# A change to a kernel

A Trainium2 kernel in Tile for eight cores. Each change is traced through the code before it is run; then its result is given, and at the end why.

## The inputs

From the reference program:

~~~python
kernel_name = 'mk_xattn_seq_d2_seqx_r2_c9be3d'
~~~

The reference program's inputs, by name, type and shape, before any split over the cores:

~~~text
x: bfloat16 [8, 100, 512]
ctx_1024: bfloat16 [8, 722, 512]
L0_xattn_wq: bfloat16 [512, 512]
L0_xattn_bq: bfloat16 [512]
L0_xattn_wk: bfloat16 [512, 512]
L0_xattn_bk: bfloat16 [512]
L0_xattn_wv: bfloat16 [512, 512]
L0_xattn_bv: bfloat16 [512]
L0_xattn_wo: bfloat16 [512, 512]
L0_xattn_bo: bfloat16 [512]
L0_xattn_ln1_g: bfloat16 [512]
L0_xattn_ln1_b: bfloat16 [512]
L0_xattn_ln2_g: bfloat16 [512]
L0_xattn_ln2_b: bfloat16 [512]
L0_xattn_w1: bfloat16 [512, 2048]
L0_xattn_b1: bfloat16 [2048]
L0_xattn_w2: bfloat16 [2048, 512]
L0_xattn_b2: bfloat16 [512]
L1_xattn_Wq: bfloat16 [512, 1024]
L1_xattn_Wk: bfloat16 [512, 1024]
L1_xattn_Wv: bfloat16 [512, 1024]
L1_xattn_Wfc: bfloat16 [1024, 512]
L1_xattn_gamma: bfloat16 [512]
L1_xattn_beta: bfloat16 [512]
~~~

## The kernel

This version passes the check below.

~~~python
from concourse import mybir
BF = mybir.dt.bfloat16
F32 = mybir.dt.float32
ACT = mybir.ActivationFunctionType
OP = mybir.AluOpType
AX = mybir.AxisListType
ENG = mybir.EngineType
SQ, SK, E = 100, 722, 512
SKP = 768
KT = 6
KN = [128] * 5 + [82]
TABLE = "natural_log_exp_and_others"
def input_shard_spec():
    b = ("core_a", "core_b", "hbm")
    return {"x": (b, None, None), "ctx_1024": (b, None, None)}
def kernel(tc, ins, outs):
    nc = tc.nc
    from contextlib import ExitStack
    with ExitStack() as es:
        cst = es.enter_context(tc.sbuf_pool(name="cst", bufs=1))
        wk_ = es.enter_context(tc.sbuf_pool(name="work", bufs=3))
        ps1 = es.enter_context(tc.psum_pool(name="ps1", bufs=2))
        psS = es.enter_context(tc.psum_pool(name="psS", bufs=4))
        es.enter_context(tc.manual_schedule(engines={ENG.PE, ENG.Activation, ENG.DVE}))
        def T(shape, dt, name):
            return cst.tile(shape, dt, name=name)
        def P1T():
            return ps1.tile([128, 2, 512], F32, name="p1")
        def S(shape=(128, 512), dt=F32):
            return psS.tile(list(shape), dt, name="s")
        craw = T([128, KT, E], BF, "craw")
        xs = T([128, E], BF, "xs")
        ctx = ins["ctx_1024"]
        for t in range(2):
            nc.sync.dma_start(out=craw[:, t, :], in_=ctx[0, t * 128 : t * 128 + 128, :])
        def wtile(key, kt, n):
            return T([128, kt, n], BF, "w_" + key), ins[key][:, :].rearrange("(k p) n -> p k n", p=128)
        wk, wk_d = wtile("L0_xattn_wk", 4, 512)
        wq, wq_d = wtile("L0_xattn_wq", 4, 512)
        wv, wv_d = wtile("L0_xattn_wv", 4, 512)
        wo, wo_d = wtile("L0_xattn_wo", 4, 512)
        w1, w1_d = wtile("L0_xattn_w1", 4, 2048)
        w2, w2_d = wtile("L0_xattn_w2", 16, 512)
        Wk = [T([128, 4, 512], BF, f"Wk{i}") for i in range(2)]
        Wk_d = ins["L1_xattn_Wk"][:, :].rearrange("(k p) n -> p k n", p=128)
        Wq, Wq_d = wtile("L1_xattn_Wq", 4, 1024)
        Wv, Wv_d = wtile("L1_xattn_Wv", 4, 1024)
        Wf, Wf_d = wtile("L1_xattn_Wfc", 8, 512)
        nc.sync.dma_start(out=Wv[:, :, 0:512], in_=Wv_d[:, :, 0:512])
        nc.sync.dma_start(out=craw[:, 2:5, :], in_=ctx[0, 256:640, :].rearrange("(t p) d -> p t d", p=128))
        nc.sync.dma_start(out=craw[:82, 5, :], in_=ctx[0, 640:722, :])
        nc.sync.dma_start(out=xs[:SQ, :], in_=ins["x"][0, :, :])
        nc.sync.dma_start(out=Wk[0][:], in_=Wk_d[:, :, 0:512])
        nc.sync.dma_start(out=wk[:], in_=wk_d)
        nc.sync.dma_start(out=wq[:], in_=wq_d)
        nc.sync.dma_start(out=wv[:], in_=wv_d)
        nc.sync.dma_start(out=Wk[1][:], in_=Wk_d[:, :, 512:1024])
        nc.sync.dma_start(out=Wv[:, :, 512:1024], in_=Wv_d[:, :, 512:1024])
        nc.sync.dma_start(out=wo[:], in_=wo_d)
        nc.sync.dma_start(out=w1[:], in_=w1_d)
        nc.sync.dma_start(out=w2[:], in_=w2_d)
        nc.sync.dma_start(out=Wq[:], in_=Wq_d)
        nc.sync.dma_start(out=Wf[:], in_=Wf_d)
        prmA = T([16, 128], BF, "prmA")
        prmB = T([24, 128], BF, "prmB")
        for i, nme in enumerate(["ln1_g", "ln1_b", "bk", "bq"]):
            nc.scalar.dma_start(out=prmA[4 * i : 4 * i + 4, :], in_=ins["L0_xattn_" + nme][:].rearrange("(a b) -> a b", b=128))
        nc.scalar.preload_act_table_set(TABLE)
        ident = T([128, 128], BF, "ident")
        nc.gpsimd.memset(ident[:], 0.0)
        nc.gpsimd.affine_select(
            out=ident[:], in_=ident[:], compare_op=OP.not_equal, fill=1.0, base=0, pattern=[[-1, 128]], channel_multiplier=1
        )
        ones = T([1, 128], BF, "ones")
        nc.gpsimd.memset(ones[:], 1.0)
        eps_t = {}
        for e in (1e-5, 1e-6):
            t = T([128, 1], F32, "eps%d" % len(eps_t))
            nc.gpsimd.memset(t[:], e)
            eps_t[e] = t
        mv = T([128, KT + 1, 2], F32, "mv")
        nc.gpsimd.memset(mv[:], 1.0)
        def bload(key):
            t = T([128, E], BF, "b_" + key)
            nc.gpsimd.dma_start(out=t[:], in_=ins[key][:].partition_broadcast(128))
            return t
        bvB = bload("L0_xattn_bv")
        for i, (nme, r0, nr) in enumerate([("ln2_g", 0, 4), ("ln2_b", 4, 4), ("b1", 8, 16)]):
            nc.gpsimd.dma_start(out=prmB[r0 : r0 + nr, :], in_=ins["L0_xattn_" + nme][:].rearrange("(a b) -> a b", b=128))
        K0T = T([128, 4, SKP], BF, "K0T")
        Q0T = T([128, 4, SQ], BF, "Q0T")
        V0 = T([128, KT, 16, 33], BF, "V0")
        K1T = T([128, 8, SKP], BF, "K1T")
        V1 = T([128, KT, 16, 65], BF, "V1")
        Q1T = T([128, 8, SQ], BF, "Q1T")
        nc.gpsimd.memset(K0T[:, :, SK:SKP], 0.0)
        nc.gpsimd.memset(K1T[:, :, SK:SKP], 0.0)
        nc.gpsimd.memset(V0[:, :, :, 32:33], 1.0)
        nc.gpsimd.memset(V1[:, :, :, 64:65], 1.0)
        sel0 = T([128, 128], BF, "sel0")
        nc.gpsimd.memset(sel0[:], 0.0)
        sel1 = T([128, 128], BF, "sel1")
        nc.gpsimd.memset(sel1[:], 0.0)
        for r in range(4):
            nc.gpsimd.memset(sel0[32 * r : 32 * r + 1, :], 1.0)
        for r in range(2):
            nc.gpsimd.memset(sel1[64 * r : 64 * r + 1, :], 1.0)
        NM = 4
        ms = []
        for i in range(NM):
            m = T([128, 128], BF, f"m{i}")
            nc.gpsimd.memset(m[:], 0.0)
            ms.append(m)
        NP = 3
        pTs = []
        for i in range(NP):
            p = T([128, 2, KT, 128], BF, f"pT{i}")
            nc.gpsimd.memset(p[:, :, :, SQ:128], 0.0)
            pTs.append(p)
        rows = T([1, 2, E], BF, "rows")
        nc.gpsimd.dma_start(out=rows[:, 0, :], in_=ins["L0_xattn_bo"][:].unsqueeze(0))
        b2B = bload("L0_xattn_b2")
        gaB = bload("L1_xattn_gamma")
        beB = bload("L1_xattn_beta")
        def rstd_of(out, var, eps):
            nc.scalar.activation(out, var, ACT.Ln, bias=eps_t[eps][: var.shape[0], :])
            nc.scalar.activation(out, out, ACT.Exp, scale=-0.5)
        st = T([128, KT + 1, 6], F32, "st")
        rs = T([128, KT + 1, 1], F32, "rs")
        cn = T([128, KT, E], BF, "cn")
        xn = T([128, E], BF, "xn")
        cT = T([128, 4, SK], BF, "cT")
        nT = T([128, 4, SK], BF, "nT")
        def ln_stats(i, src, n):
            nc.vector.bn_stats(st[:n, i, :], src)
            nc.vector.bn_aggr(mv[:n, i, :], st[:n, i, :])
        def ln_apply(i, dst, src, n):
            nc.vector.tensor_scalar(dst, src, mv[:n, i, 0:1], rs[:n, i, :], OP.subtract, OP.mult)
        HK = [(0, 384), (384, 338)]
        def raw_tr(t):
            n = KN[t]
            ps = S((128, 4, 128), BF)
            for d in range(4):
                nc.tensor.transpose(ps[:, d, :n], craw[:n, t, d * 128 : (d + 1) * 128], ident[:n, :n])
            nc.scalar.copy(cT[:, :, t * 128 : t * 128 + n], ps[:, :, :n])
        def ln_tr(hf, d, eng):
            k0, kw = HK[hf]
            ps = S((128, 384), BF)
            for t in range(3 * hf, 3 * hf + 3):
                n = KN[t]
                nc.tensor.transpose(
                    ps[:, t * 128 - k0 : t * 128 - k0 + n], cn[:n, t, d * 128 : (d + 1) * 128], ident[:n, :n]
                )
            if eng == 0:
                nc.vector.tensor_scalar(nT[:, d, k0 : k0 + kw], ps[:, :kw], G1[:, d : d + 1], B1[:, d : d + 1], OP.mult, OP.add)
            else:
                nc.scalar.activation(
                    nT[:, d, k0 : k0 + kw], ps[:, :kw], ACT.Identity, bias=B1[:, d : d + 1], scale=G1[:, d : d + 1]
                )
        def transp4(dst, src, scale=None, bias=None):
            ps = S((128, 4, 128), BF)
            for d in range(4):
                nc.tensor.transpose(ps[:, d, :SQ], src[:SQ, d * 128 : (d + 1) * 128], ident[:SQ, :SQ])
            if scale is None:
                nc.vector.tensor_copy(dst[:], ps[:, :, :SQ])
            else:
                for d in range(4):
                    nc.vector.tensor_scalar(
                        dst[:, d, :], ps[:, d, :SQ], scale[:, d : d + 1], bias[:, d : d + 1], OP.mult, OP.add
                    )
        def kproj(ps, j, w, src, hf):
            for d in range(4):
                nc.tensor.matmul(
                    ps, w[:, d, j * 128 : (j + 1) * 128], src[:, d, hf * 361 : hf * 361 + 361], start=d == 0, stop=d == 3
                )
        def k1_full(j):
            ps = P1T()
            for hf in range(2):
                kproj(ps[:, hf, :361], j % 4, Wk[j // 4], cT, hf)
            nc.scalar.copy(K1T[:, j, 0:SK].rearrange("p (h k) -> p h k", h=2), ps[:, :, :361])
        def k1_half(j, hf):
            ps = S()
            kproj(ps[:, :361], j % 4, Wk[j // 4], cT, hf)
            nc.scalar.copy(K1T[:, j, hf * 361 : hf * 361 + 361], ps[:, :361])
        def k0_half(j, hf):
            ps = S()
            kproj(ps[:, :361], j, wk, nT, hf)
            nc.scalar.activation(K0T[:, j, hf * 361 : hf * 361 + 361], ps[:, :361], ACT.Identity, bias=BK[:, j : j + 1])
        def v1_half(t, hf):
            n = KN[t]
            ps = S()
            for d in range(4):
                nc.tensor.matmul(
                    ps[:n, :], cT[:, d, t * 128 : t * 128 + n], Wv[:, d, hf * 512 : hf * 512 + 512], start=d == 0, stop=d == 3
                )
            nc.scalar.copy(V1[:n, t, hf * 8 : hf * 8 + 8, 0:64], ps[:n, :].rearrange("p (h e) -> p h e", e=64))
        def v0_one(t, _):
            n = KN[t]
            ps = S()
            for d in range(4):
                nc.tensor.matmul(ps[:n, :], nT[:, d, t * 128 : t * 128 + n], wv[:, d, :], start=d == 0, stop=d == 3)
            nc.vector.tensor_tensor(
                V0[:n, t, :, 0:32],
                ps[:n, :].rearrange("p (h e) -> p h e", e=32),
                bvB[:n, :].rearrange("p (h e) -> p h e", e=32),
                OP.add,
            )
        def q_proj(dst, w, src, g, bias):
            ps = S((128, 4, 128), F32)
            for j in range(4):
                for d in range(4):
                    nc.tensor.matmul(
                        ps[:, j, :SQ], w[:, d, (g + j) * 128 : (g + j + 1) * 128], src[:, d, :], start=d == 0, stop=d == 3
                    )
            if bias is None:
                nc.vector.tensor_copy(dst[:, g : g + 4, :], ps[:, :, :SQ])
            else:
                nc.vector.tensor_tensor(
                    dst[:, g : g + 4, :], ps[:, :, :SQ], bias.unsqueeze(2).to_broadcast([128, 4, SQ]), OP.add
                )
        fill = []
        def filler(k=1):
            for _ in range(k):
                if fill:
                    f, a, b = fill.pop(0)
                    f(a, b)
        warm = T([128, 512], BF, "warm")
        nc.vector.memset(warm[:], 0.0)
        wps = S()
        for i in range(7):
            nc.tensor.matmul(wps[:], warm[:, 0:128], warm[:])
        for t in range(2):
            ln_stats(t, craw[:, t, :], 128)
            raw_tr(t)
        v1_half(0, 0)
        v1_half(1, 0)
        for t in range(2, 5):
            ln_stats(t, craw[:, t, :], 128)
            if t == 2:
                rstd_of(rs[:, 0:3, 0], mv[:, 0:3, 1], 1e-5)
            raw_tr(t)
        v1_half(2, 0)
        for t in range(3):
            ln_apply(t, cn[:, t, :], craw[:, t, :], 128)
        ln_stats(5, craw[:82, 5, :], 82)
        raw_tr(5)
        v1_half(3, 0)
        v1_half(4, 0)
        ln_stats(6, xs[:SQ, :], SQ)
        pA_ps = S((128, 16), BF)
        nc.tensor.transpose(pA_ps[:, :16], prmA[:16, :], ident[:16, :16])
        PA = T([128, 16], F32, "PA")
        nc.vector.tensor_copy(PA[:], pA_ps[:, :16])
        G1, B1, BK, BQ = [PA[:, 4 * i : 4 * i + 4] for i in range(4)]
        rstd_of(rs[:, 3:7, 0], mv[:, 3:7, 1], 1e-5)
        for t in range(3, 6):
            ln_apply(t, cn[: KN[t], t, :], craw[: KN[t], t, :], KN[t])
        ln_apply(6, xn[:SQ, :], xs[:SQ, :], SQ)
        v1_half(5, 0)
        for d in range(4):
            ln_tr(0, d, d % 2)
        k1_full(0)
        for d in range(4):
            ln_tr(1, d, d % 2)
        xnT = T([128, 4, SQ], BF, "xnT")
        transp4(xnT, xn, G1, B1)
        k1_full(1)
        k0_half(0, 0)
        k0_half(0, 1)
        q_proj(Q0T, wq, xnT, 0, BQ)
        k1_full(2)
        OT0 = T([128, 4, SQ], BF, "OT0")
        OT1 = T([128, 8, SQ], BF, "OT1")
        class Attn:
            def __init__(self, L):
                self.L = L
                self.QT, self.KT_, self.V, self.OT = (Q0T, K0T, V0, OT0) if L == 0 else (Q1T, K1T, V1, OT1)
                self.dh = 32 if L == 0 else 64
                self.R = 4 if L == 0 else 2
                self.sel = sel0 if L == 0 else sel1
                self.scale = 1.0 / 32**0.5 if L == 0 else 1.0 / 8.0
                self.copy = nc.scalar.copy if L else nc.vector.tensor_copy
                self.mT = {}
                self.oq = None
                self.ready = None
            def loc(self, p, k):
                h = 2 * p + k
                return h // self.R, (h % self.R) * self.dh
            def p1(self, p, k):
                j, a = self.loc(p, k)
                m = ms[p % NM]
                tl = P1T()
                for hf in range(2):
                    yield nc.tensor.matmul(
                        tl[:SQ, hf, :361],
                        self.QT[a : a + self.dh, j, :],
                        self.KT_[a : a + self.dh, j, hf * 361 : hf * 361 + 361],
                    )
                nc.vector.tensor_reduce(m[:SQ, a : a + 1], tl[:SQ, :, :361], AX.XY, OP.max, negate=True)
            def mt(self, p):
                m = ms[p % NM]
                ps = S((128, 128), BF)
                nc.tensor.transpose(ps[:, :SQ], m[:SQ, :], ident[:SQ, :SQ])
                mT = wk_.tile([128, SQ], BF, name="mT")
                self.copy(mT[:], ps[:, :SQ])
                self.mT[p] = mT
            def p2(self, p, k, h, s=None):
                j, a = self.loc(p, k)
                dh = self.dh
                if s is None:
                    s = S()
                for i in range(3):
                    kt = 3 * h + i
                    yield nc.tensor.matmul(
                        s[:, i * SQ : (i + 1) * SQ],
                        self.KT_[a : a + dh, j, kt * 128 : kt * 128 + 128],
                        self.QT[a : a + dh, j, :],
                        start=i == 0,
                        stop=False,
                    )
                yield nc.tensor.matmul(
                    s[:, : 3 * SQ],
                    self.sel[a : a + dh, :],
                    self.mT[p][a : a + dh, :].unsqueeze(1).to_broadcast([dh, 3, SQ]),
                    start=False,
                    stop=True,
                )
                nc.scalar.activation(
                    pTs[p % NP][:, k, 3 * h : 3 * h + 3, :SQ],
                    s[:, : 3 * SQ].rearrange("p (k q) -> p k q", q=SQ),
                    ACT.Exp,
                    scale=self.scale,
                )
            def av(self, p):
                dh = self.dh
                w = dh + 1
                o = S((128, 2, w))
                for k in range(2):
                    h = 2 * p + k
                    for kt in range(KT):
                        n = KN[kt]
                        nc.tensor.matmul(
                            o[:, k, :], pTs[p % NP][:n, k, kt, :], self.V[:n, kt, h, :], start=kt == 0, stop=kt == KT - 1
                        )
                pg = 1 if self.L else 2
                if p % pg == 0:
                    self.oq = wk_.tile([128, 2 * pg, dh], BF, name=f"oq{self.L}")
                c = 2 * (p % pg)
                ri = wk_.tile([128, 2], F32, name="ri")
                nc.vector.reciprocal(ri[:SQ, :], o[:SQ, :, dh])
                nc.vector.tensor_tensor(
                    self.oq[:SQ, c : c + 2, :], o[:SQ, :, 0:dh], ri[:SQ, :].unsqueeze(2).to_broadcast([SQ, 2, dh]), OP.mult
                )
                if p % pg == pg - 1:
                    self.ready = (p // pg, self.oq)
            def fin(self):
                if self.ready is None:
                    return
                j, oq = self.ready
                self.ready = None
                ps = S((128, 128), BF)
                nc.tensor.transpose(ps[:, :SQ], oq[:SQ].rearrange("p h e -> p (h e)"), ident[:SQ, :SQ])
                self.copy(self.OT[:, j, :], ps[:, :SQ])
        def inter(*gens):
            gens = [g for g in gens if g is not None]
            while gens:
                for g in list(gens):
                    try:
                        next(g)
                    except StopIteration:
                        gens.remove(g)
        fill += [(k0_half, 1, 0), (k0_half, 1, 1)] + [(v0_one, t, 0) for t in range(3)]
        fill += [(k0_half, 2, 0), (k0_half, 2, 1)] + [(v0_one, t, 0) for t in range(3, 6)]
        fill += [(k0_half, 3, 0), (k0_half, 3, 1)]
        fill += [(k1_half, j, hf) for j in range(3, 8) for hf in range(2)]
        fill += [(v1_half, t, 1) for t in range(KT)]
        A = Attn(0)
        lag = 3
        NF0 = [(1, 1), (1, 2), (1, 1), (1, 2), (1, 1), (1, 1), (1, 1), (1, 1), (1, 0), (1, 0), (1, 0), (0, 0)]
        for b in range(8 + lag + 1):
            has1, c, d = b < 8, b - lag, b - lag - 1
            has2 = 0 <= c < 8
            inter(
                A.p1(b, 0) if has1 else None,
                A.p2(c, 0, 0) if has2 else None,
                A.p2(c, 1, 0) if has2 else None,
            )
            if 0 <= b - 1 < 8:
                A.mt(b - 1)
            A.fin()
            filler(NF0[b][0])
            inter(
                A.p1(b, 1) if has1 else None,
                A.p2(c, 0, 1) if has2 else None,
                A.p2(c, 1, 1) if has2 else None,
            )
            if 0 <= d < 8:
                A.av(d)
            filler(NF0[b][1])
        psx = P1T()
        psx = psx[:, 0, :]
        nc.tensor.matmul(psx[:SQ, :], ident[:SQ, :SQ], xs[:SQ, :], start=True, stop=False)
        nc.tensor.matmul(psx[:SQ, :], ones[0:1, :SQ], rows[0:1, 0, :], start=False, stop=False)
        for j in range(3):
            nc.tensor.matmul(psx[:SQ, :], OT0[:, j, :], wo[:, j, :], start=False, stop=False)
        A.fin()
        filler(1)
        nc.tensor.matmul(psx[:SQ, :], OT0[:, 3, :], wo[:, 3, :], start=False, stop=True)
        PB = T([128, 24], F32, "PB")
        st2 = T([128, 6], F32, "st2")
        mv2 = T([128, 2], F32, "mv2")
        rs2 = T([128, 1], F32, "rs2")
        yn = T([128, E], BF, "yn")
        nc.vector.bn_stats(st2[:SQ, :], psx[:SQ, :])
        nc.vector.bn_aggr(mv2[:SQ, :], st2[:SQ, :])
        rstd_of(rs2[:SQ, :], mv2[:SQ, 1:2], 1e-5)
        pB_ps = S((128, 24), BF)
        nc.tensor.transpose(pB_ps[:, :24], prmB[:24, :], ident[:24, :24])
        nc.vector.tensor_copy(PB[:], pB_ps[:, :24])
        filler(3)
        G2, B2, BH = PB[:, 0:4], PB[:, 4:8], PB[:, 8:24]
        nc.vector.tensor_scalar(yn[:SQ, :], psx[:SQ, :], mv2[:SQ, 0:1], rs2[:SQ, :], OP.subtract, OP.mult)
        ynT = T([128, 4, SQ], BF, "ynT")
        nc.scalar.preload_act_table(ACT.Gelu)
        transp4(ynT, yn, G2, B2)
        x1b = T([128, E], F32, "x1b")
        nc.vector.tensor_tensor(x1b[:SQ, :], psx[:SQ, :], b2B[:SQ, :], OP.add)
        hT = T([128, 16, SQ], BF, "hT")
        for g in range(4):
            ps = S((128, 4, 128))
            for j in range(4):
                i = 4 * g + j
                for d in range(4):
                    nc.tensor.matmul(
                        ps[:, j, :SQ], w1[:, d, i * 128 : (i + 1) * 128], ynT[:, d, :], start=d == 0, stop=d == 3
                    )
            for j in range(4):
                i = 4 * g + j
                nc.scalar.activation(hT[:, i, :], ps[:, j, :SQ], ACT.Gelu, bias=BH[:, i : i + 1])
        ps = S()
        for i in range(16):
            nc.tensor.matmul(ps[:SQ, :], hT[:, i, :], w2[:, i, :], start=i == 0, stop=i == 15)
        nc.scalar.preload_act_table_set(TABLE)
        x2 = T([128, E], F32, "x2")
        x2h = T([128, E], BF, "x2h")
        x2l = T([128, E], BF, "x2l")
        nc.vector.tensor_tensor(x2h[:SQ, :], ps[:SQ, :], x1b[:SQ, :], OP.add)
        x2T = T([128, 4, SQ], BF, "x2T")
        filler(2)
        transp4(x2T, x2h)
        nc.vector.tensor_tensor(x2[:SQ, :], ps[:SQ, :], x1b[:SQ, :], OP.add)
        nc.gpsimd.tensor_tensor(x2l[:SQ, :], x2[:SQ, :], x2h[:SQ, :], OP.subtract)
        q_proj(Q1T, Wq, x2T, 0, None)
        q_proj(Q1T, Wq, x2T, 4, None)
        A = Attn(1)
        lag = 2
        NF1 = [(1, 1), (1, 1), (1, 0)]
        while len(fill) > 5:
            filler(1)
        for b in range(8):
            c, d = b - lag, b - lag - 1
            has2 = c >= 0
            inter(A.p1(b, 0), A.p2(c, 1, 0) if has2 else None)
            if b < 3:
                filler(NF1[b][0])
            if b >= 1:
                A.mt(b - 1)
            A.fin()
            if d >= 0:
                A.av(d)
            inter(A.p1(b, 1), A.p2(c, 0, 0) if has2 else None)
            if has2:
                inter(A.p2(c, 0, 1), A.p2(c, 1, 1))
            if b < 3:
                filler(NF1[b][1])
        psz = P1T()
        psz = psz[:, 0, :]
        def fc(j):
            nc.tensor.matmul(psz[:SQ, :], OT1[:, j, :], Wf[:, j, :], start=False, stop=j == 7)
        inter(A.p2(6, 0, 0), A.p2(6, 1, 0))
        A.mt(7)
        A.fin()
        A.av(5)
        nc.tensor.matmul(psz[:SQ, :], ident[:SQ, :SQ], x2h[:SQ, :], start=True, stop=False)
        inter(A.p2(6, 0, 1), A.p2(6, 1, 1))
        nc.tensor.matmul(psz[:SQ, :], ident[:SQ, :SQ], x2l[:SQ, :], start=False, stop=False)
        for j in range(3):
            fc(j)
        inter(A.p2(7, 0, 0), A.p2(7, 1, 0))
        A.fin()
        tl = P1T()
        inter(A.p2(7, 0, 1, tl[:, 0, :]), A.p2(7, 1, 1, tl[:, 1, :]))
        A.av(6)
        fc(3)
        fc(4)
        A.fin()
        A.av(7)
        fc(5)
        fc(6)
        A.fin()
        fc(7)
        st3 = T([128, 6], F32, "st3")
        mv3 = T([128, 2], F32, "mv3")
        rs3 = T([128, 1], F32, "rs3")
        nc.vector.bn_stats(st3[:SQ, :], psz[:SQ, :])
        nc.vector.bn_aggr(mv3[:SQ, :], st3[:SQ, :])
        rstd_of(rs3[:SQ, :], mv3[:SQ, 1:2], 1e-6)
        zn = T([128, E], F32, "zn")
        nc.vector.scalar_tensor_tensor(zn[:SQ, :], psz[:SQ, :], mv3[:SQ, 0:1], gaB[:SQ, :], OP.subtract, OP.mult)
        mine = T([128, E], BF, "mine")
        nc.vector.scalar_tensor_tensor(mine[:SQ, :], zn[:SQ, :], rs3[:SQ, :], beB[:SQ, :], OP.mult, OP.add)
        every = T([128, 8, E], BF, "every")
        with tc.collective(replica_groups=[list(range(8))], shared_outs=[every[:SQ]], sems=1) as cc:
            (recv,) = cc.sems
            inc = cc.remote_dma_broadcast_einops(every[:SQ], mine[:SQ, :], remote_sem=recv, repeat="R p f -> S p R f")
            cc.wait_inc(recv, inc, acquire=[every[:SQ]])
        nc.sync.dma_start(out=outs[0][:, :, :].rearrange("r p f -> p r f"), in_=every[:SQ])
~~~

## The check

Each version is built for the chip and then run in the instruction-level simulator with its race detector on. The run must end, and the outputs must be finite and agree with the reference within bounds. A version can fail by a data race, a semaphore race, a deadlock, NaN or inf, wrong values, a read of memory that it has not written, or a refusal by the build. The simulator fills memory that was never written with NaN and refuses most reads of bytes that still belong to an earlier tile. Tile gives a tile its slot at its first write; tiles of one tag take their slots in the order in which the code first writes them, while other ready work may be reordered; a deadlock over slots is found when the kernel is built. The race detector takes semaphore waits and drains, with what follows from them, as order. Queue order serves between TensorE's matmuls and transposes, except in the row-tile case below; on another engine it does not order a compute instruction's write after an earlier compute instruction's read, whatever the distance. It also counts as data races, when nothing orders them, two engines on one PSUM bank and 32-partition quadrant, reads included; two matmuls from different row tiles of one tiling mode into one bank and quadrant; and two Pool instructions in which different Q7 cores both read or both write the same 16 partitions, the cores being counted from each operand's start partition. A wait on an engine's compute instruction covers its earlier compute instructions. Most reads of SBUF or PSUM bytes last written under another tensor's name are refused, padding included.

## Change 1, to the kernel above

~~~diff
--- before.py
+++ after.py
@@ -31,8 +31,10 @@
         craw = T([128, KT, E], BF, "craw")
         xs = T([128, E], BF, "xs")
         ctx = ins["ctx_1024"]
-        for t in range(2):
-            nc.sync.dma_start(out=craw[:, t, :], in_=ctx[0, t * 128 : t * 128 + 128, :])
+        nc.sync.dma_start(out=craw[:, 0, :], in_=ctx[0, 0:128, :])
+        nc.scalar.dma_start(out=craw[:, 1, :], in_=ctx[0, 128:256, :])
+        nc.scalar.dma_start(out=craw[:, 2, :], in_=ctx[0, 256:384, :])
+        nc.scalar.dma_start(out=craw[:, 3:5, :], in_=ctx[0, 384:640, :].rearrange("(t p) d -> p t d", p=128))
         def wtile(key, kt, n):
             return T([128, kt, n], BF, "w_" + key), ins[key][:, :].rearrange("(k p) n -> p k n", p=128)
         wk, wk_d = wtile("L0_xattn_wk", 4, 512)
@@ -46,8 +48,8 @@
         Wq, Wq_d = wtile("L1_xattn_Wq", 4, 1024)
         Wv, Wv_d = wtile("L1_xattn_Wv", 4, 1024)
         Wf, Wf_d = wtile("L1_xattn_Wfc", 8, 512)
-        nc.sync.dma_start(out=Wv[:, :, 0:512], in_=Wv_d[:, :, 0:512])
-        nc.sync.dma_start(out=craw[:, 2:5, :], in_=ctx[0, 256:640, :].rearrange("(t p) d -> p t d", p=128))
+        for i in range(2):
+            nc.sync.dma_start(out=Wv[:, 2 * i : 2 * i + 2, 0:512], in_=Wv_d[:, 2 * i : 2 * i + 2, 0:512])
         nc.sync.dma_start(out=craw[:82, 5, :], in_=ctx[0, 640:722, :])
         nc.sync.dma_start(out=xs[:SQ, :], in_=ins["x"][0, :, :])
         nc.sync.dma_start(out=Wk[0][:], in_=Wk_d[:, :, 0:512])
@@ -63,8 +65,6 @@
         nc.sync.dma_start(out=Wf[:], in_=Wf_d)
         prmA = T([16, 128], BF, "prmA")
         prmB = T([24, 128], BF, "prmB")
-        for i, nme in enumerate(["ln1_g", "ln1_b", "bk", "bq"]):
-            nc.scalar.dma_start(out=prmA[4 * i : 4 * i + 4, :], in_=ins["L0_xattn_" + nme][:].rearrange("(a b) -> a b", b=128))
         nc.scalar.preload_act_table_set(TABLE)
         ident = T([128, 128], BF, "ident")
         nc.gpsimd.memset(ident[:], 0.0)
@@ -80,6 +80,8 @@
             eps_t[e] = t
         mv = T([128, KT + 1, 2], F32, "mv")
         nc.gpsimd.memset(mv[:], 1.0)
+        for i, nme in enumerate(["ln1_g", "ln1_b", "bk", "bq"]):
+            nc.gpsimd.dma_start(out=prmA[4 * i : 4 * i + 4, :], in_=ins["L0_xattn_" + nme][:].rearrange("(a b) -> a b", b=128))
         def bload(key):
             t = T([128, E], BF, "b_" + key)
             nc.gpsimd.dma_start(out=t[:], in_=ins[key][:].partition_broadcast(128))
@@ -142,7 +144,7 @@
             ps = S((128, 4, 128), BF)
             for d in range(4):
                 nc.tensor.transpose(ps[:, d, :n], craw[:n, t, d * 128 : (d + 1) * 128], ident[:n, :n])
-            nc.scalar.copy(cT[:, :, t * 128 : t * 128 + n], ps[:, :, :n])
+            (nc.vector.tensor_copy if t < 2 else nc.scalar.copy)(cT[:, :, t * 128 : t * 128 + n], ps[:, :, :n])
         def ln_tr(hf, d, eng):
             k0, kw = HK[hf]
             ps = S((128, 384), BF)
@@ -227,25 +229,26 @@
         warm = T([128, 512], BF, "warm")
         nc.vector.memset(warm[:], 0.0)
         wps = S()
-        for i in range(7):
+        for i in range(5):
             nc.tensor.matmul(wps[:], warm[:, 0:128], warm[:])
-        for t in range(2):
+        raw_tr(0)
+        raw_tr(1)
+        for t in range(3):
             ln_stats(t, craw[:, t, :], 128)
-            raw_tr(t)
         v1_half(0, 0)
         v1_half(1, 0)
-        for t in range(2, 5):
-            ln_stats(t, craw[:, t, :], 128)
-            if t == 2:
-                rstd_of(rs[:, 0:3, 0], mv[:, 0:3, 1], 1e-5)
-            raw_tr(t)
+        raw_tr(2)
+        raw_tr(3)
         v1_half(2, 0)
+        rstd_of(rs[:, 0:3, 0], mv[:, 0:3, 1], 1e-5)
+        raw_tr(4)
+        v1_half(3, 0)
+        raw_tr(5)
+        v1_half(4, 0)
         for t in range(3):
             ln_apply(t, cn[:, t, :], craw[:, t, :], 128)
-        ln_stats(5, craw[:82, 5, :], 82)
-        raw_tr(5)
-        v1_half(3, 0)
-        v1_half(4, 0)
+        for t in range(3, 6):
+            ln_stats(t, craw[: KN[t], t, :], KN[t])
         ln_stats(6, xs[:SQ, :], SQ)
         pA_ps = S((128, 16), BF)
         nc.tensor.transpose(pA_ps[:, :16], prmA[:16, :], ident[:16, :16])
@@ -369,33 +372,28 @@
                         next(g)
                     except StopIteration:
                         gens.remove(g)
-        fill += [(k0_half, 1, 0), (k0_half, 1, 1)] + [(v0_one, t, 0) for t in range(3)]
-        fill += [(k0_half, 2, 0), (k0_half, 2, 1)] + [(v0_one, t, 0) for t in range(3, 6)]
+        fill += [(k0_half, 1, 0), (k0_half, 1, 1)] + [(v0_one, t, 0) for t in range(6)]
+        fill += [(k0_half, 2, 0), (k0_half, 2, 1)]
         fill += [(k0_half, 3, 0), (k0_half, 3, 1)]
         fill += [(k1_half, j, hf) for j in range(3, 8) for hf in range(2)]
         fill += [(v1_half, t, 1) for t in range(KT)]
         A = Attn(0)
-        lag = 3
-        NF0 = [(1, 1), (1, 2), (1, 1), (1, 2), (1, 1), (1, 1), (1, 1), (1, 1), (1, 0), (1, 0), (1, 0), (0, 0)]
-        for b in range(8 + lag + 1):
-            has1, c, d = b < 8, b - lag, b - lag - 1
+        NF0 = [(2, 2), (2, 2), (1, 1), (1, 1), (1, 1), (1, 1), (1, 1), (1, 1), (1, 1), (0, 0)]
+        for b in range(10):
+            has1, c, d = b < 8, b - 1, b - 2
             has2 = 0 <= c < 8
-            inter(
-                A.p1(b, 0) if has1 else None,
-                A.p2(c, 0, 0) if has2 else None,
-                A.p2(c, 1, 0) if has2 else None,
-            )
-            if 0 <= b - 1 < 8:
-                A.mt(b - 1)
+            for k in range(2):
+                inter(
+                    A.p1(b, k) if has1 else None,
+                    A.p2(c, 0, k) if has2 else None,
+                    A.p2(c, 1, k) if has2 else None,
+                )
             A.fin()
+            if d >= 0:
+                A.av(d)
             filler(NF0[b][0])
-            inter(
-                A.p1(b, 1) if has1 else None,
-                A.p2(c, 0, 1) if has2 else None,
-                A.p2(c, 1, 1) if has2 else None,
-            )
-            if 0 <= d < 8:
-                A.av(d)
+            if has1:
+                A.mt(b)
             filler(NF0[b][1])
         psx = P1T()
         psx = psx[:, 0, :]
@@ -453,46 +451,33 @@
         q_proj(Q1T, Wq, x2T, 0, None)
         q_proj(Q1T, Wq, x2T, 4, None)
         A = Attn(1)
-        lag = 2
-        NF1 = [(1, 1), (1, 1), (1, 0)]
-        while len(fill) > 5:
-            filler(1)
+        inter(A.p1(0, 0))
         for b in range(8):
-            c, d = b - lag, b - lag - 1
-            has2 = c >= 0
-            inter(A.p1(b, 0), A.p2(c, 1, 0) if has2 else None)
-            if b < 3:
-                filler(NF1[b][0])
+            inter(A.p1(b, 1))
             if b >= 1:
                 A.mt(b - 1)
             A.fin()
-            if d >= 0:
-                A.av(d)
-            inter(A.p1(b, 1), A.p2(c, 0, 0) if has2 else None)
-            if has2:
-                inter(A.p2(c, 0, 1), A.p2(c, 1, 1))
-            if b < 3:
-                filler(NF1[b][1])
+            if b >= 2:
+                A.av(b - 2)
+            filler(1)
+            if b >= 1:
+                inter(A.p2(b - 1, 0, 0), A.p2(b - 1, 1, 0))
+                inter(A.p2(b - 1, 0, 1), A.p2(b - 1, 1, 1))
+            if b < 7:
+                inter(A.p1(b + 1, 0))
         psz = P1T()
         psz = psz[:, 0, :]
         def fc(j):
             nc.tensor.matmul(psz[:SQ, :], OT1[:, j, :], Wf[:, j, :], start=False, stop=j == 7)
-        inter(A.p2(6, 0, 0), A.p2(6, 1, 0))
+        nc.tensor.matmul(psz[:SQ, :], ident[:SQ, :SQ], x2h[:SQ, :], start=True, stop=False)
         A.mt(7)
         A.fin()
-        A.av(5)
-        nc.tensor.matmul(psz[:SQ, :], ident[:SQ, :SQ], x2h[:SQ, :], start=True, stop=False)
-        inter(A.p2(6, 0, 1), A.p2(6, 1, 1))
+        A.av(6)
         nc.tensor.matmul(psz[:SQ, :], ident[:SQ, :SQ], x2l[:SQ, :], start=False, stop=False)
-        for j in range(3):
+        inter(A.p2(7, 0, 0), A.p2(7, 1, 0))
+        inter(A.p2(7, 0, 1), A.p2(7, 1, 1))
+        for j in range(5):
             fc(j)
-        inter(A.p2(7, 0, 0), A.p2(7, 1, 0))
-        A.fin()
-        tl = P1T()
-        inter(A.p2(7, 0, 1, tl[:, 0, :]), A.p2(7, 1, 1, tl[:, 1, :]))
-        A.av(6)
-        fc(3)
-        fc(4)
         A.fin()
         A.av(7)
         fc(5)
~~~

### Trace

1. The diff, in order.
- Load hunk: `craw` slice 0 stays on sync; slices 1, 2 and 3:5 go to the scalar queue. The first half of `Wv` becomes two sync DMAs over k 0:2 and 2:4. The `prmA` loads move to the gpsimd queue after `memset(mv)`.
- `raw_tr`: the PSUM copy runs on VectorE for t<2.
- Prologue: five warm matmuls, with transposes, statistics and `v1_half` reordered.
- `fill`: all six `v0_one` come before the k0 halves of j=2.
- L0 loop: lag 1, ten trips, and `mt(b)` at the end of its own trip.
- L1 loop: p1 one half ahead, p2 of b-1, av of b-2.
- Tail: `psz`, `fc` and `fin` reordered; the spare P1T tile `tl` goes.

2. Are all bytes of `craw` and `Wv` still written? `craw` slices: 0 (sync), 1, 2, 3:5 as tokens 384:640 (scalar), and 5 on 82 rows (sync). The destinations are disjoint and the shapes match: 256 rows as two groups of 128. `Wv[:, 0:2, 0:512]` and `[:, 2:4, 0:512]` cover the first half, and the second half has its own DMA. All are plain copies, legal from SP and ACT. Each reader waits on its own writers' semaphores, so the change of queue costs no order.

3. Does `prmA` on gpsimd reach its reader? Four DMAs fill rows 0:4, 4:8, 8:12 and 12:16. The reader is `transpose(pA_ps[:, :16], prmA[:16, :], ...)`. The Pool work ahead of them is memsets with no input from PE, so no circle arises. The source dtype equals the destination dtype, BF.

4. The VectorE copy in `raw_tr` reads bf16 PSUM and writes bf16 SBUF. The Trainium skill page on PSUM allows VectorE reads of any dtype at element alignment. There is one PSUM input. Columns t*128 of `cT` are written by DVE for t=0,1 and by ACT for 2..5, all disjoint.

5. Prologue order.
- PE: warm ×5, tr0, tr1, v1(0), v1(1), tr2, tr3, v1(2), tr4, v1(3), tr5, v1(4). Each v1(t) follows tr(t).
- psS slots: wps 0, tr0 1, tr1 2, v1(0) 3, v1(1) reuses 0 (wps has no reader), tr2 reuses 1 after the DVE copy.
- DVE: memset, copy0, copy1, stats 0..2. ACT: v1 copies 0 and 1, tr copies 2 and 3, v1 copy 2, `rstd_of(rs[:, 0:3, 0] ...)`.
- Can the fixed orders form a cycle? ACT's rstd waits for stats 2, which waits for a DMA that ACT issued earlier. DVE `ln_apply` 0..2 waits for rstd, which waits for v1(2) on PE, which waits for ACT's tr2 copy. DVE has already issued the two copies PE needs. No edge leads back.

6. Statistics coverage. mv 0..2 are written before the first rstd. mv 3, 4, 5 (82 rows) and 6 (100 rows) are written before `rs[:, 3:7, 0]`. Remaining rows hold 1.0 from the Pool memset. `ln_apply` 3..6 follows that rstd. v1_half(5,0) remains after tr5.

7. `fill` count. Items: 0,1 are K0 j=1; 2..7 are V0 0..5; 8,9 are K0 j=2; 10,11 are K0 j=3; 12..21 are K1 j=3..7; 22..27 are the V1 second halves. Pops: b=0 four (0..3), b=1 four (4..7), b=2..8 two each (8..21), b=9 none, total 22. After the loop come 1, 3 and 2 more, making 28.
- p1(2) reads K0 j=1: written in b=0.
- p1(4) reads j=2: items 8,9 fall in b=2.
- p1(6) reads j=3: items 10,11 fall in b=3.
- av(0), in trip b=2, reads `self.V[:n, kt, h, :]` over all six kt: items 2..7 end in b=1.
L1 finds K1 and V1 whole, and its `filler(1)` does nothing.

8. L0 trips by hand.
- b=0: p1(0,0), p1(0,1), fills 0,1, `mt(0)`, fills 2,3.
- b=1: p1(1,k) beside p2(0,0,k) and p2(0,1,k), where k serves as h, so all four (k,h) pairs occur. mT[0] exists. Then `mt(1)`.
- b=5: p2(4), fin (nothing), av(3), which makes `ready` = (1, oq).
- b=6: fin writes OT0[1].
- b=8: p2(7), fin writes OT0[2] (av(5) ran in b=7), av(6).
- b=9: every generator is None, av(7); NF0[9] exists.
After the loop the j<3 matmuls read OT0 0..2, then `A.fin()` writes OT0[3] before its matmul. This holds.

9. Could the buffers run short? An inter holds one P1T and two S; each is read by its max or exp when its generator ends. ps1 has 2 slots, psS has 4. The S tiles of fin, av, fill and mt are consumed in order. In work, mT(c) is finished with before mT(c+1) is written, against three bufs; oq0 lives over two trips. pTs[p % 3] is written by p2 and read one trip later.

10. Fixed-order cycle in L0? PE: p1, p2, fin transpose, av, fill, mt. DVE: two maxima, fin copy, reciprocal and product, fill work, mT copy. av waits on ACT's exps, which wait on p2 and on work written before them. DVE's order mirrors PE's.

11. ms reuse: p1 writes columns a of ms[p % 4]. In L1, ms[0] keeps an L0 value in column 32. sel1 is one only in rows 0 and 64, so that finite value is multiplied by zero. Harmless.

12. L1 by hand.
- Before the loop: p1(0,0). b=0: p1(0,1), p1(1,0).
- b=1: p1(1,1), mt(0), p2(0) all four, p1(2,0).
- b=2: mt(1), av(0), p2(1). b=3: fin writes OT1[0], av(1).
- b=7: p1(7,1), mt(6), fin writes OT1[4], av(5), p2(6).
- Tail: mt(7), fin writes OT1[5], av(6), p2(7), fc 0..4, fin writes OT1[6], av(7), fc 5 and 6, fin writes OT1[7], fc 7.
mt(b-1) sees both halves. pTs: p2(7) writes slot 1, last read by av(4) in b=6. Each fc reads a written OT1.

13. `psz` opens with start=True on the x2h product and ends at j == 7. Does another start clear its bits? Other groups run in psS banks, and no P1T follows. Within p2 both row tiles (a=0, a=64) use separate S tiles; the two halves of p1 share one row tile. No bank sees two row tiles unordered. x2l is made by Pool well ahead and the PE waits on it. `psx` is last read by x1b before L1's P1T tiles recycle it.

14. Weighing. No step left a fault. The riskiest new access is av(0) in trip b=2 reading every kt of V0; `[(v0_one, t, 0) for t in range(6)]` with NF0 starting `(2, 2), (2, 2)` closes it. A slot or ordering fault in the fixed schedule is the remaining doubt. The forecast is that the version passes.

Verdict before the run: it passes the check (chance of passing: 90 in 100).

### Result

The version passed the check.

## Why change 1 passed

A near version read memory that it had not written, or went out of bounds:

~~~text
concourse.bass_interp.WorkerFailure: Worker process crashed during simulation: 1 (exit code 1), 2 (exit code 1), 3 (exit code 1), 4 (exit code 1), 5 (exit code 1), 6 (exit code 1), 7 (exit code 1), 8 (exit code 1)
Worker 1 raised RuntimeError: Attempt to read data for sbuf tensor V0_167 (id: 29) accessed memory that's partially uninitialized
(The other workers' errors are in this exception's `raised`, and on stderr.)
~~~

From that version to this one:

~~~diff
--- before.py
+++ after.py
@@ -373,6 +373,6 @@
                     except StopIteration:
                         gens.remove(g)
-        fill += [(k0_half, 1, 0), (k0_half, 1, 1)] + [(v0_one, t, 0) for t in range(3)]
-        fill += [(k0_half, 2, 0), (k0_half, 2, 1)] + [(v0_one, t, 0) for t in range(3, 6)]
+        fill += [(k0_half, 1, 0), (k0_half, 1, 1)] + [(v0_one, t, 0) for t in range(6)]
+        fill += [(k0_half, 2, 0), (k0_half, 2, 1)]
         fill += [(k0_half, 3, 0), (k0_half, 3, 1)]
         fill += [(k1_half, j, hf) for j in range(3, 8) for hf in range(2)]
~~~

The easiest place to break is `A.av(d)` with d = b - 2. It now first runs in trip b=2, before that trip's `filler(NF0[b][0])`. It reads `self.V[:n, kt, h, :]` for all six kt, so all six `v0_one` items must be popped in trips 0 and 1.

NF0 starts `(2, 2), (2, 2)`, which pops eight items. With `[(v0_one, t, 0) for t in range(6)]` behind the two k0 halves, V0 occupies items 2 to 7, exactly inside those eight.

The near version put `(k0_half, 2, 0), (k0_half, 2, 1)` after `range(3)`. Its eight pops were two K0 j=1 halves, V0 0 to 2, two K0 j=2 halves and V0 3. V0 4 and 5 were items 8 and 9, popped only after av(0) had been issued. Their `memset(V0[:, :, :, 32:33], 1.0)` column was already written, which agrees with the message naming V0 and "partially uninitialized". The message does not name the reader; it is likely av(0) at kt=4.

The moved K0 j=2 halves are popped in b=2, still before p1(4) in b=4. The deciding rule comes from the code (trace order and pop counts) and from the check's refusal of unwritten reads.

On a chip. No chip run of this version is shown, and a pass in the simulator leaves that open.

The trace in hindsight. The forecast was right. Steps 7 and 8 decided it: four pops in each of trips 0 and 1, V0 as items 2 to 7, av(0) in b=2. Recounted, the 28 items, the 22 pops in the loop and the 1, 3 and 2 after it all hold.

Step 9 is short in one figure: "oq0 lives over two trips". Its tile is filled in two trips and read in a third: av(2) in b=4, av(3) in b=5, fin in b=6. The three bufs still suffice. Step 3 says that the Pool work ahead of the `prmA` loads "is memsets"; the `affine_select` on `ident` is ahead of them too. It takes no input from PE either, so its conclusion stands.

The pass settles, for the checker, step 14's doubt about "A slot or ordering fault in the fixed schedule".

To carry over. When a software pipeline's lag is shortened and its producers sit in a filler list, count the pops issued before the first consumer and check that every tile it reads lies among the popped items.
